# A change to a kernel

A Trainium2 kernel in raw Bass. Each change is traced through the code before it is run; then its result is given, and at the end why.

## The inputs

The reference program's inputs, by name, type and shape:

~~~text
x: float32 [32, 256, 256]
ctx_1024: float32 [32, 256, 256]
g_xattn: float32 [2]
g_ffn: float32 [2]
L0_xattn_Wq: float32 [256, 256]
L0_xattn_bq: float32 [256]
L0_xattn_Wk: float32 [256, 16]
L0_xattn_bk: float32 [16]
L0_xattn_Wv: float32 [256, 16]
L0_xattn_bv: float32 [16]
L0_xattn_Wo: float32 [256, 256]
L0_xattn_bo: float32 [256]
L0_ffn_norm1_w: float32 [256]
L0_ffn_w1: float32 [1024, 256]
L0_ffn_act_scale: float32 [1]
L0_ffn_act_bias: float32 [1]
L0_ffn_norm2_w: float32 [1024]
L0_ffn_w2: float32 [256, 1024]
L1_xattn_Wq: float32 [256, 256]
L1_xattn_Wkv: float32 [32, 256]
L1_xattn_Wc: float32 [256, 256]
L1_ffn_n1_w: float32 [256]
L1_ffn_n2_w: float32 [256]
L1_ffn_wq: float32 [256, 256]
L1_ffn_wk: float32 [256, 256]
L1_ffn_wv: float32 [256, 256]
L1_ffn_wo: float32 [256, 256]
L1_ffn_qn_w: float32 [16]
L1_ffn_kn_w: float32 [16]
L1_ffn_gate_w: float32 [4, 256]
L1_ffn_e0_up: float32 [512, 256]
L1_ffn_e0_down: float32 [256, 512]
L1_ffn_e1_w1: float32 [512, 256]
L1_ffn_e1_w2: float32 [512, 256]
L1_ffn_e1_down: float32 [256, 512]
L1_ffn_e2_l1: float32 [512, 256]
L1_ffn_e2_l2: float32 [512, 512]
L1_ffn_e2_l3: float32 [512, 512]
L1_ffn_e2_l4: float32 [256, 512]
L1_ffn_e3_down: float32 [256, 256]
L1_ffn_e3_up: float32 [512, 256]
L1_ffn_e3_out: float32 [256, 512]
~~~

## The kernel

This version passes the check below. Parts that the changes do not touch are left out, as marked.

~~~python
import concourse.bass as bass
from concourse import mybir
from contextlib import ExitStack
F32 = mybir.dt.float32
BF16 = mybir.dt.bfloat16
U32 = mybir.dt.uint32
ALU = mybir.AluOpType
ACT = mybir.ActivationFunctionType
AX = mybir.AxisListType
P = 128
B, S, D = 32, 256, 256
NT = B * S // P
H, DK = 16, 16
DC = D // P
HID1 = 1024
# ... lines 16 to 18 left out
LN_EPS, EPS_NORM, EPS_Q, EPS_RMS = 1e-5, 1e-8, 1e-5, 1.1920929e-07
RND = 12582912.0
NEG = -1e30
def sl(i, n):
    return bass.ds(i, n)
# ... lines 24 to 40 left out
class Kernel:
# ... lines 42 to 45 left out
    def build(self):
        nc = self.nc
        with ExitStack() as c:
            def sb(name, shape, dt=F32):
                return c.enter_context(nc.sbuf_tensor(name, shape, dt))
# ... lines 51 to 53 left out
            self.RRMS = sb("rrms", [P, NT])
# ... lines 55 to 61 left out
            self.PS = c.enter_context(nc.psum_tensor("psum", [P, 8, 512], F32))
# ... lines 63 to 66 left out
            with nc.sbuf_tensor("x_all", [P, NT, D], F32) as self.X:
# ... lines 68 to 73 left out
    def load_phase(self):
        nc, a = self.nc, self.a
        with ExitStack() as c:
            def sem(name):
                return c.enter_context(nc.semaphore("ld_" + name))
            x_in = [sem(f"x_in{n}") for n in range(4)]
            gates_in, ident, stats, gates = sem("gates_in"), sem("ident"), sem("stats"), sem("gates")
            marks = sem("marks")
            MARK = c.enter_context(nc.sbuf_tensor("select_column", [P, 1], F32))
            G = c.enter_context(nc.sbuf_tensor("gates_raw", [P, 4], F32))
# ... lines 84 to 122 left out
    def norm_params(self, eps, rms_eps, raw=False):
        nc = self.nc
        step, sq_in, sq_out = self.np_step, self.np_var, self.np_root
        roots_before, n_roots = self.np_roots, 1 if rms_eps is None else 2
        self.np_roots += n_roots
        V, T, R, U = (self.NORM[:, k] for k in range(4))
        st, v = self.ST, nc.vector
        def on_vector(dve):
# ... lines 131 to 142 left out
            mean, rstd, rrms = self.MEAN[:], self.RSTD[:], self.RRMS[:]
# ... lines 144 to 167 left out
    def mqa(self, kind):
# ... lines 169 to 172 left out
        with ExitStack() as c:
            def sb(name, shape, dt=F32):
                return c.enter_context(nc.sbuf_tensor(f"{L}_{name}", shape, dt))
            def sem(name):
                return c.enter_context(nc.semaphore(f"{L}_{name}"))
# ... lines 178 to 219 left out
            w_in, consts = sem("weights_in"), sem("consts")
# ... lines 221 to 224 left out
            ke_ready, qt_ready, vp_ready = sem("k_by_parity"), sem("q_by_parity"), sem("v_ones")
# ... lines 226 to 228 left out
            nm_step, rec_ready, stats = sem("neg_max_step"), sem("rec_ready"), sem("stats")
# ... lines 230 to 236 left out
            ITEMS = [x for x in ORDER if x[0] in "vTOPpN"]
            FIRST, LAST = 2, B - 4
            def there(i, x):
                if not isinstance(i, int):
                    return True
                if x == "NM1-":
                    return 0 <= i < B
                if x[-1] == "-":
                    return 1 <= i <= B
                if x[0] == "x":
                    return -1 <= i < B
                if x[0] == "t" or x in ("v0", "T0"):
                    return 0 <= i < B
                if x[0] == "s" or x in ("NM0", "NM1"):
                    return -1 <= i < B - 1
                if x == "N":
                    return -3 <= i < B - 3
                return -2 <= i < B - 2
# ... lines 255 to 263 left out
            NB = len(ITEMS)
# ... lines 265 to 283 left out
            def known(b, least):
                return not (isinstance(b, int) and b < least)
# ... lines 286 to 320 left out
                def step(s):
                    if there(s[0], "p0"):
                        ctx(at(s, 2))
                steps(sp.Fori, prologue, step, lambda s: None)
            @block.gpsimd
            def _(pool):
# ... lines 327 to 388 left out
                def bias(s):
                    b, _, _ = s
                    pool.wait_ge(xn_ready, b + 1)
                    xs = self.X[:, sl(2 * b, 2), :]
# ... lines 393 to 401 left out
                def step(s):
                    i = s[0]
                    if there(i, "s0"):
                        queries(at(s, 1))
                        ones(at(s, 1))
                    if there(i, "p0"):
                        split(at(s, 2))
                        keys(at(s, 2))
                        if not gathered:
                            bias(at(s, 2))
# ... lines 412 to 487 left out
                def step(s):
                    for x in PAIR_ACT[kind].split():
                        item(x, s)
# ... lines 491 to 495 left out
            def _(dve):
# ... lines 497 to 577 left out
                def post(s):
                    b = s[0] - 1
                    xs = self.X[:, sl(2 * b, 2), :]
# ... lines 581 to 617 left out
                def step(s):
                    for x in PAIR_DVE[kind].split():
                        item(x, s)
# ... lines 621 to 626 left out
            def _(pe):
                mm, tr = nc.tensor.matmul, nc.tensor.transpose
# ... lines 629 to 786 left out
                def step(s):
                    for x in ORDER:
                        item(x, s)
# ... lines 790 to 793 left out
    def mha(self):
        nc, a = self.nc, self.a
        norm_on_vector, norm_on_scalar = self.norm_params(LN_EPS, EPS_RMS)
        with ExitStack() as c:
            def sb(name, shape, dt=F32):
                return c.enter_context(nc.sbuf_tensor(f"d_{name}", shape, dt))
            def sem(name):
                return c.enter_context(nc.semaphore(f"d_{name}"))
# ... lines 802 to 807 left out
            SQ = sb("qk_sq", [P, 2, 2 * D])
# ... lines 809 to 830 left out
            YB = sb("y", [P, 2, D])
# ... lines 832 to 839 left out
            w_in, w_scaled, consts = sem("weights_in"), sem("w_scaled"), sem("consts")
# ... lines 841 to 843 left out
            sq_step, ms_ready, ln_ready, rt_ready = sem("sq_step"), sem("ms_ready"), sem("ln_ready"), sem("rt_ready")
            newton, qk_normed = sem("newton"), sem("qk_normed")
            split_step, ke_ready, qt_ready, vp_ready = sem("high_low"), sem("k_by_parity"), sem("q_by_parity"), sem("v_ones")
            sc_ready, sc_used = sem("scores_ready"), sem("scores_used")
            st_ready, exp_done = sem("scores_t_ready"), sem("exp_done")
            nm_step, rec_ready, stats = sem("neg_max_step"), sem("rec_ready"), sem("stats")
            xr_ready, x1_out = sem("xr_ready"), sem("x1_out")
            y_ready, y_out = sem("y_ready"), sem("y_out")
            ORDER = MHA_PE.split()
            ITEMS = [x for x in ORDER if x[0] in "vTOPpN"]
            FIRST, LAST = 2, B - 4
            EARLY = ("p0", "p1", "p2")
            def there(i, x):
                if not isinstance(i, int):
                    return True
                if x == "NM1-":
                    return 0 <= i < B
                if x[-1] == "-":
                    return 1 <= i <= B
                if x[0] == "t" or x == "v0":
                    return 0 <= i < B
                if x[0] == "x":
                    return -1 <= i < B
                if x[0] == "s" or x in ("NM0", "NM1"):
                    return -1 <= i < B - 1
                if x == "N":
                    return -4 <= i < B - 4
                if x in EARLY:
                    return -3 <= i < B - 3
                return -2 <= i < B - 2
# ... lines 874 to 883 left out
            NB = len(ITEMS)
# ... lines 885 to 903 left out
            def known(b, least):
                return not (isinstance(b, int) and b < least)
# ... lines 906 to 935 left out
                def step(s):
                    i = s[0]
                    if there(i, "PR-"):
                        store(s)
# ... lines 940 to 1008 left out
                def step(s):
                    i = s[0]
                    queries(s, 1)
                    if there(i, "s0"):
                        keys(at(s, 1), 1)
                        ones(at(s, 1))
                        queries(at(s, 1), 0)
                    if there(i, "p5"):
                        split(at(s, 2))
                        keys(at(s, 2), 0)
# ... lines 1019 to 1094 left out
                def step(s):
                    for x in MHA_ACT.split():
                        item(x, s)
# ... lines 1098 to 1102 left out
            def _(dve):
# ... lines 1104 to 1186 left out
                def post(s):
                    b = s[0] - 1
                    xs = self.X[:, sl(2 * b, 2), :]
                    dve.wait_ge(xr_ready, 2 * b + 2)
                    f = filled(dve, s, "PR-")
                    v.tensor_tensor(XR[:, :, M0:D], XR[:, :, M0:D], w_bank[f][:, 0:2 * MW].rearrange("p (t d) -> p t d", t=2), ALU.add).then_inc(free[f], 1)
# ... lines 1193 to 1195 left out
                    v.scalar_tensor_tensor(YB[:], XR[:], self.TG[:, 3:4], xs, ALU.mult, ALU.add).then_inc(y_ready, 1)
                    for t in range(2):
                        v.bn_stats(self.ST[:, sl(2 * b + t, 1), :].rearrange("p o s -> p (o s)"), XR[:, t, :]).then_inc(stats, 1)
# ... lines 1199 to 1226 left out
                def step(s):
                    for x in MHA_DVE.split():
                        item(x, s)
                def tail(s):
                    for x in ("T0-", "T1-", "PX-", "PR-"):
                        item(x, s)
                    dve.wait_ge(stats, 2 * B)
                steps(dve.Fori, prologue, step, tail)
            @block.tensor
            def _(pe):
                mm, tr = nc.tensor.matmul, nc.tensor.transpose
# ... lines 1238 to 1297 left out
                def scores_t(s, u):
                    b, j, n = s
                    m, c, r = u // 8, u // 4 % 2, u % 4
                    if u % 8 == 0:
                        pe.wait_ge(qt_ready, 6 * b + 3 * m + 3)
# ... lines 1303 to 1321 left out
                def both(s, slots):
                    runs = []
                    for u in slots:
                        if there(s[0], f"t{u}"):
                            runs.append(scores_t(s, u))
                        if there(s[0], f"s{u}"):
# ... lines 1328 to 1331 left out
                def values(s, x):
# ... lines 1333 to 1337 left out
                    for k in range(2):
                        first = k * P
                        for e in range(2):
                            for r in range(4):
                                g = 4 * half + r
                                cols = slice(512 + e * P, 512 + (e + 1) * P) if k else slice(e * S, (e + 1) * S)
                                i = mm(w_bank[f][32 * r:32 * r + 32, e * S + first:(e + 1) * S], VP[:, n, k, 2 * g + e, :], EX[:, g, cols],
                                       start=k == 0 and e == 0, stop=True, skip_group_check=True)
                    i.then_inc(full[f], 1)
                def item(x, s):
                    if not there(s[0], x):
# ... lines 1349 to 1355 left out
                    elif x in ("T0-", "T1-"):
# ... lines 1357 to 1362 left out
                        for u in range(4):
                            t_ = tr(w_bank[f][:, u * P:(u + 1) * P], OV[:, k, u * P:(u + 1) * P], self.IDF[:])
# ... lines 1365 to 1370 left out
                    elif x == "PR-":
                        evicted((s, "OT-"), s, x)
                        f = use(s, x)
                        for t in range(2):
                            for cc in range(DC):
                                t_ = mm(w_bank[f][:, t * MW:(t + 1) * MW], OT[:, cc, t * P:(t + 1) * P], Wo[:, cc], start=cc == 0, stop=cc == DC - 1)
                        t_.then_inc(full[f], 1)
                    elif x in ("NM0", "NM1-"):
# ... lines 1379 to 1381 left out
                        for u in range(4):
                            t_ = tr(w_bank_b[f][:, u * P:(u + 1) * P], NMS[:, m, u, :], self.IDB[:])
# ... lines 1384 to 1392 left out
                    item("NM0", started(-1))
                def step(s):
                    for x in ORDER:
                        item(x, s)
                def tail(s):
                    for x in ORDER:
                        if x[-1] == "-" and x != "NM1-":
                            item(x, s)
                steps(pe.Fori, prologue, step, tail)
    def bit_ffn(self):
# ... lines 1403 to 1408 stand in the diff
            def sem(name):
                return c.enter_context(nc.semaphore(f"b_{name}"))
            WF = sb("w_float", [P, 2, KH1 * HID1])
            W1 = sb("w1", [P, KH1, HID1], BF16)
            W2 = sb("w2", [P, KH2, D], BF16)
# ... lines 1414 to 1475 stand in the diff
                g.memset(ONES[:], 1.0).then_inc(ones, 1)
                g.memset(MINUS_RND[:], -RND).then_inc(ones, 1)
                pool.wait_ge(ones, 2)
            @block.scalar
            def _(act):
# ... lines 1481 to 1524 stand in the diff
                v = nc.vector
                norm_on_vector(dve)
                def setup_link(ins):
# ... lines 1528 to 1648 stand in the diff
            def _(pe):
                mm, tr = nc.tensor.matmul, nc.tensor.transpose
                pe.wait_ge(ones, 1)
                pe.wait_ge(sums, 2)
                mm(SB, ONES[:], WS[:], start=True, stop=True)
                w2_abs = R[:].rearrange("p n (k f) -> p (n k) f", f=512)
                for k in range(4):
# ... lines 1656 to 1699 stand in the diff
    def experts(self):
        nc, a = self.nc, self.a
        norm_on_vector, norm_on_scalar = self.norm_params(EPS_RMS, None, raw=True)
        NG, TG_ = NT // 4, 4
        plain = ("e3_up", "e2_l2", "e2_l3")
        blocks = {name: n for name, _, n in self.EXPERT_LAYERS}
        chunks = {name: n for name, n, _ in self.EXPERT_LAYERS}
        names = [name for name, _, _ in self.EXPERT_LAYERS]
        source = {"e2_l2": "e2_l1", "e3_up": "e3_down", "e2_l3": "e2_l2"}
        outs = [("e2_l4", "e2_l3", 2), ("e1_down", "e1_w2", 1), ("e0_down", "e0_up", 0), ("e3_out", "e3_up", 3)]
        NBLK = sum(blocks.values())
        NSPLIT = blocks["e2_l1"] + blocks["e3_down"] + blocks["e2_l2"]
        start_of, at = {}, 0
# ... lines 1713 to 1720 left out
        def known(g, least):
            return not (isinstance(g, int) and g < least)
        def more(g):
            return not (isinstance(g, int) and g == NG - 1)
        def steps(loop, step):
            for g in range(2):
                step(g, 0, g)
            with loop(1, NG // 2 - 1) as j:
# ... lines 1729 to 1732 left out
        with ExitStack() as c:
            def sb(name, shape, dt=F32):
                return c.enter_context(nc.sbuf_tensor(f"e_{name}", shape, dt))
            def sem(name):
                return c.enter_context(nc.semaphore(f"e_{name}"))
# ... lines 1738 to 1744 left out
            N2 = sb("n2", [P, DC])
            LG = sb("logits", [P, TG_, E])
            PAIRS = sb("pairs", [P, TG_, E, E])
            BEFORE = sb("before", [P, E, E])
# ... lines 1749 to 1753 left out
            XB = sb("x1", [P, TG_, D])
# ... lines 1755 to 1784 left out
            def _(sp):
                def rows_in(g):
                    sp.dma_start(XB[:], self.x1_rows[:, sl(4 * g, 4), :]).then_inc(xb_in, 16)
# ... lines 1788 to 1791 left out
                sp.dma_start(N2[:], a["E_n2"]).then_inc(const_in, 16)
                sp.dma_start(GR[:], a["E_gate"].rearrange("(c p) e -> p c e", p=P)).then_inc(const_in, 16)
                weights_in("e3_down", "e2_l1", "e3_up", "e2_l2", "e0_up", "e2_l3", "e1_w1", "e1_w2")
                def step(g, j, n):
                    if more(g):
                        sp.wait_ge(t_ready, 4 * g + 2)
                        rows_in(g + 1)
                    if known(g, 1):
                        sp.wait_ge(y_out, 16 * g)
                    sp.dma_start(Y[:], self.out_rows[:, sl(4 * g, 4), :]).then_inc(y_in, 16)
                    if isinstance(g, int) and g == 0:
                        sp.wait_ge(w_low, 2 * (len(names) - len(plain)))
                        for name, _, _ in outs:
                            sp.dma_start(WO[name], a["E_" + name][:, M0:].rearrange("(c p) h -> p c h", p=P)).then_inc(out_in, 16)
                    sp.wait_ge(o_used, 16 * g + 16)
                    sp.dma_start(self.out_rows[:, sl(4 * g, 4), :], Y[:]).then_inc(y_out, 16)
# ... lines 1808 to 1810 left out
            def _(pool):
                g = nc.gpsimd
                cn = [0]
                def const(ins):
                    cn[0] += 1
                    ins.then_inc(consts, 1)
# ... lines 1817 to 1824 left out
                for name in plain:
                    high, low = WT[name]
                    pool.wait_ge(raw_in[name], 16)
                    for cc in range(chunks[name]):
                        done += 1
                        pool.wait_ge(w_high_act, done)
                        g.tensor_tensor(low[:, cc], RAW[name][:, cc], high[:, cc].bitcast(F32), ALU.subtract).then_inc(w_low_pool, 1)
            @block.scalar
            def _(act):
                s_ = nc.scalar
                norm_on_scalar(act)
                def rows_t(g, cc):
                    act.wait_ge(t_ready, 4 * g + cc + 1)
                    s_.activation(XT[:, 0, cc], tb, ACT.Copy).then_inc(xt_high, 1)
                def logits_t(g):
                    act.wait_ge(t_ready, 4 * g + 3)
                    s_.activation(LT[:], tb, ACT.Copy).then_inc(tb_free, 1)
                def high(name):
                    act.wait_ge(raw_in[name], 16)
                    for cc in range(chunks[name]):
                        s_.activation(WT[name][0][:, cc], RAW[name][:, cc], ACT.Copy).then_inc(w_high_act, 1)
# ... lines 1846 to 1877 left out
            def _(dve):
# ... lines 1879 to 1881 left out
                def gate(ins):
                    gn[0] += 1
                    ins.then_inc(gate_step, 1)
# ... lines 1885 to 1890 left out
                def rows_low(g, cc):
                    dve.wait_ge(xt_high, 2 * g + cc + 1)
                    v.tensor_tensor(XT[:, 1, cc], tb, XT[:, 0, cc].bitcast(F32), ALU.subtract).then_inc(tb_free, 1)
# ... lines 1894 to 1896 left out
                def weights(name, done):
                    high, low = WT[name]
                    dve.wait_ge(raw_in[name], 16)
                    for cc in range(DC):
                        v.tensor_scalar(high[:, cc], RAW[name][:, cc], N2[:, cc:cc + 1], None, ALU.mult).then_inc(w_high, 1)
                    dve.wait_ge(w_high, done)
                    for cc in range(DC):
                        v.scalar_tensor_tensor(low[:, cc], RAW[name][:, cc], N2[:, cc:cc + 1], high[:, cc].bitcast(F32),
                                               ALU.mult, ALU.subtract).then_inc(w_low, 1)
# ... lines 1906 to 1995 left out
            def _(pe):
                mm = nc.tensor.matmul
# ... lines 1998 to 2106 left out
~~~

## The check

Each version is built for the chip and then run in the instruction-level simulator with its race detector on. The run must end, and the outputs must be finite and agree with the reference within bounds. A version can fail by a data race, a semaphore race, a deadlock, NaN or inf, wrong values, a read of memory that it has not written, or a refusal by the build. The simulator fills memory that was never written with NaN and refuses most reads of bytes that still belong to an earlier tile.

## Change 1, to the kernel above

~~~diff
--- before.py
+++ after.py
@@ -1403,6 +1403,8 @@
         nc, a = self.nc, self.a
         norm_on_vector, norm_on_scalar = self.norm_params(LN_EPS, EPS_NORM)
         KH1, KH2 = DC, HID1 // P
+        K = 4
+        NQ = NT // K
         with ExitStack() as c:
             def sb(name, shape, dt=F32):
                 return c.enter_context(nc.sbuf_tensor(f"b_{name}", shape, dt))
@@ -1414,62 +1416,67 @@
             N1 = sb("n1", [P, D])
             N2 = sb("n2", [P, HID1])
             AB = sb("act_scale_bias", [P, 2])
+            SIGN = sb("act_sign", [P, 1])
+            ROOT = sb("act_root", [P, 4])
+            BIAS = sb("act_bias_signed", [P, 1])
             ONES = sb("ones", [P, P])
+            MINUS_RND = sb("minus_rnd", [P, 1])
             WS = sb("w_sum", [P, 1])
             WM = sb("w_mean", [P, 2])
             WI = sb("w_scale", [P, 2])
             WG = sb("w2_mean_gate", [P, 1])
-            XB = sb("xb", [P, D])
-            QA = sb("qa", [P, D])
-            QB = sb("qb", [P, D], BF16)
-            QT = sb("qt", [P, KH1, P], BF16)
-            S1 = sb("s1", [P, 4])
-            C1 = sb("c1", [P, 2])
-            R = sb("r", [P, 2, HID1])
-            G = sb("g", [P, 2, HID1])
-            MINUS_RND = sb("minus_rnd", [P, 1])
+            XB = sb("xb", [P, K, D])
+            QA = sb("qa", [P, K, D])
+            QT = sb("qt", [P, K, KH1, P], BF16)
+            MX1 = sb("max1", [P, K])
+            S1 = sb("s1", [P, 3, K])
+            C1 = sb("c1", [P, 2, K])
+            R = sb("relu", [P, 2, HID1])
+            G = sb("g", [P, 2, K, HID1])
             SQ = sb("sq", [P, HID1])
-            S2 = sb("s2", [P, 12])
-            MSQ = sb("msq", [P, 1])
-            Y2 = sb("y2", [P, HID1])
-            Q2 = sb("q2", [P, HID1])
-            Q2B = sb("q2b", [P, HID1], BF16)
-            Q2T = sb("q2t", [P, KH2, P], BF16)
-            C2 = sb("c2", [P, 2])
+            MSQ = sb("sum_sq", [P, 2, K])
+            Y2 = sb("y2", [P, K, HID1])
+            MX2 = sb("max2", [P, K])
+            S2 = sb("s2", [P, 8, K])
+            C2 = sb("c2", [P, 2, K])
+            Q2 = sb("q2", [P, K, HID1])
+            Q2T = sb("q2t", [P, 2, KH2, P], BF16)
             PS = self.PS
-            TB = PS[:, 0, 0:P].bitcast(BF16)
+            TB = PS[:, 0, :]
             HB = [PS[:, 1 + 2 * n:3 + 2 * n, :] for n in range(2)]
-            T2B = PS[:, 5, :].bitcast(BF16)
-            YB = PS[:, 6, 0:D]
+            T2 = PS[:, 5:7, :].rearrange("p k f -> p (k f)")
+            YB = [PS[:, 7, n * D:(n + 1) * D] for n in range(2)]
             SB = PS[:, 7, 0:1]
             W2_COLS = PS[:, 1:5, :].rearrange("p k f -> p (k f)")
             w_in, ones, sums, w_sum, w_ready = sem("w_in"), sem("ones"), sem("sums"), sem("w_sum"), sem("w_ready")
-            q_ready, qt_ready, qt_evac = sem("q_ready"), sem("qt_psum"), sem("qt_sbuf")
-            h_ready, r_ready, g_ready, sq_ready = sem("h_ready"), sem("relu_ready"), sem("g_ready"), sem("sum_sq_ready")
-            ms_ready, root_ready, q2f_ready, y2_ready = sem("ms_ready"), sem("root_ready"), sem("q2_float_ready"), sem("y2_ready")
+            act_in, act_abs, act_root = sem("act_in"), sem("act_abs"), sem("act_root")
+            xb_ready, max1_ready, chain_f, qa_ready, c1_ready = sem("xb_ready"), sem("max1_ready"), sem("chain_f"), sem("qa_ready"), sem("c1_ready")
+            qt_ready, qt_evac, h_ready = sem("qt_psum"), sem("qt_sbuf"), sem("h_ready")
+            r_ready, g_ready, sq_ready = sem("relu_ready"), sem("g_ready"), sem("sum_sq_ready")
+            y2_ready, max2_ready, ms_ready, root_ready, chain_m = sem("y2_ready"), sem("max2_ready"), sem("ms_ready"), sem("root_ready"), sem("chain_m")
             q2_ready, q2t_ready, q2t_evac, y_ready, y_used = sem("q2_ready"), sem("q2t_psum"), sem("q2t_sbuf"), sem("y_ready"), sem("y_used")
-            c1_ready, front_step, back_step, stats = sem("c1_ready"), sem("front_step"), sem("back_step"), sem("stats")
+            stats = sem("stats")
             block = c.enter_context(nc.Block())
             def steps(loop, step):
-                for t in range(-2, 2):
-                    step(t, t % 2)
-                with loop(1, NT // 2 - 1) as j:
+                for p in range(-1, 2):
+                    step(p, p % 2)
+                with loop(1, NQ // 2 - 1) as j:
                     for n in range(2):
                         step(2 * j + n, n)
-                for t in range(NT - 2, NT + 2):
-                    step(t, t % 2)
-            def there(t, d):
-                return not isinstance(t, int) or 0 <= t + d < NT
+                for p in range(NQ - 2, NQ + 1):
+                    step(p, p % 2)
+            def there(p, d):
+                return not isinstance(p, int) or 0 <= p + d < NQ
             def known(t, least):
                 return not (isinstance(t, int) and t < least)
             @block.sync
             def _(sp):
+                sp.dma_start(N1[:], a["L0_ffn_norm1_w"][None, :].broadcast_to((P, D))).then_inc(act_in, 16)
                 sp.dma_start(WF[:, 0, :].rearrange("p (c h) -> p c h", c=KH1), a["B_w1"].rearrange("(c p) h -> p c h", p=P)).then_inc(w_in, 16)
                 sp.dma_start(WF[:, 1, :].rearrange("p (c h) -> p c h", c=KH2), a["B_w2"].rearrange("(c p) h -> p c h", p=P)).then_inc(w_in, 16)
-                sp.dma_start(N1[:], a["L0_ffn_norm1_w"][None, :].broadcast_to((P, D))).then_inc(w_in, 16)
-                sp.dma_start(N2[:], a["L0_ffn_norm2_w"][None, :].broadcast_to((P, HID1))).then_inc(w_in, 16)
                 sp.dma_start(AB[:, 0:1], a["L0_ffn_act_scale"][None, :].broadcast_to((P, 1))).then_inc(w_in, 16)
                 sp.dma_start(AB[:, 1:2], a["L0_ffn_act_bias"][None, :].broadcast_to((P, 1))).then_inc(w_in, 16)
+                sp.dma_start(N2[:], a["L0_ffn_norm2_w"][None, :].broadcast_to((P, HID1))).then_inc(w_in, 16)
             @block.gpsimd
             def _(pool):
                 g = nc.gpsimd
@@ -1481,44 +1488,61 @@
                 s_ = nc.scalar
                 norm_on_scalar(act)
                 act.wait_ge(ones, 2)
-                act.wait_ge(w_in, 16 * 6)
+                act.wait_ge(w_in, 16 * 5)
                 s_.activation(R[:].rearrange("p n h -> p (n h)"), WF[:, 1, :], ACT.Abs).then_inc(sums, 1)
-                def root(t):
-                    act.wait_ge(ms_ready, t + 1)
-                    s_.activation(S2[:, 1:2], S2[:, 0:1], ACT.Sqrt).then_inc(root_ready, 1)
-                def last(t):
+                act.wait_ge(act_abs, 2)
+                s_.activation(ROOT[:, 1:2], ROOT[:, 0:1], ACT.Sqrt).then_inc(act_root, 1)
+                def codes(u, pair):
+                    act.wait_ge(qt_ready, 2 * u + pair + 1)
+                    if known(u, 1):
+                        act.wait_ge(h_ready, 4 * (u - 1) + 2 * pair + 2)
+                    s_.activation(QT[:, 2 * pair:2 * pair + 2], TB.rearrange("p (k c q) -> p k c q", k=2, c=KH1), ACT.Identity,
+                                  bias=MINUS_RND[:]).then_inc(qt_evac, 1)
+                def root(p):
+                    act.wait_ge(ms_ready, p + 1)
+                    s_.activation(S2[:, 1], S2[:, 0], ACT.Sqrt).then_inc(root_ready, 1)
+                def codes2(q, k):
+                    t = 4 * q + k
                     act.wait_ge(q2t_ready, t + 1)
-                    s_.activation(Q2T[:], T2B.rearrange("p (c q) -> p c q", c=KH2), ACT.Copy).then_inc(q2t_evac, 1)
-                def relu(t, n):
-                    act.wait_ge(c1_ready, t + 1)
+                    if known(t, 2):
+                        act.wait_ge(y_ready, t - 1)
+                    s_.activation(Q2T[:, k % 2].rearrange("p c q -> p (c q)"), T2, ACT.Identity, bias=MINUS_RND[:]).then_inc(q2t_evac, 1)
+                def squares(u, n, k):
+                    t = 4 * u + k
+                    if k == 0:
+                        act.wait_ge(c1_ready, u + 1)
                     act.wait_ge(h_ready, t + 1)
                     if known(t, 2):
                         act.wait_ge(g_ready, t - 1)
-                    s_.activation(R[:, n].rearrange("p (k f) -> p k f", k=2), HB[n], ACT.Relu, scale=C1[:, n:n + 1]).then_inc(r_ready, 1)
-                def squares(t, n):
+                    s_.activation(R[:, k % 2].rearrange("p (k f) -> p k f", k=2), HB[k % 2], ACT.Relu, scale=C1[:, n, k:k + 1]).then_inc(r_ready, 1)
+                    act.wait_ge(r_ready, t + 1)
+                    if known(u, 2):
+                        act.wait_ge(y2_ready, 4 * (u - 2) + k + 1)
+                    s_.activation(G[:, n, k], R[:, k % 2], ACT.Square).then_inc(g_ready, 1)
                     act.wait_ge(g_ready, t + 1)
-                    s_.activation(SQ[:], G[:, n], ACT.Square, bias=AB[:, 1:2], accum_out=MSQ[:]).then_inc(sq_ready, 1)
-                def front(t):
-                    act.wait_ge(qt_ready, t + 1)
-                    s_.activation(QT[:], TB.rearrange("p (c q) -> p c q", c=KH1), ACT.Copy).then_inc(qt_evac, 1)
-                def middle(t):
-                    act.wait_ge(q2f_ready, t + 1)
-                    if known(t, 1):
-                        act.wait_ge(q2t_ready, t)
-                    s_.activation(Q2B[:], Q2[:], ACT.Identity, bias=MINUS_RND[:]).then_inc(q2_ready, 1)
-                def step(t, n):
-                    if there(t, 1):
-                        relu(t + 1, 1 - n)
-                    if there(t, 0):
-                        root(t)
-                    if there(t, -1):
-                        last(t - 1)
-                    if there(t, 2):
-                        front(t + 2)
-                    if there(t, 0):
-                        middle(t)
-                    if there(t, 1):
-                        squares(t + 1, 1 - n)
+                    if known(u, 2):
+                        act.wait_ge(ms_ready, u - 1)
+                    s_.activation(SQ[:], G[:, n, k], ACT.Square, bias=BIAS[:], accum_out=MSQ[:, n, k:k + 1]).then_inc(sq_ready, 1)
+                def step(p, n):
+                    if there(p, 1):
+                        codes(p + 1, 0)
+                        codes(p + 1, 1)
+                    if there(p, 0):
+                        root(p)
+                    if there(p, -1):
+                        codes2(p - 1, 0)
+                        codes2(p - 1, 1)
+                    if there(p, 1):
+                        squares(p + 1, 1 - n, 0)
+                    if there(p, -1):
+                        codes2(p - 1, 2)
+                    if there(p, 1):
+                        squares(p + 1, 1 - n, 1)
+                    if there(p, -1):
+                        codes2(p - 1, 3)
+                    if there(p, 1):
+                        squares(p + 1, 1 - n, 2)
+                        squares(p + 1, 1 - n, 3)
                 steps(act.Fori, step)
             @block.vector
             def _(dve):
@@ -1528,121 +1552,181 @@
                     self.np_steps += 1
                     ins.then_inc(self.np_step, 1)
                     dve.wait_ge(self.np_step, self.np_steps)
-                dve.wait_ge(w_in, 16 * 6)
+                NF, NM_ = 4, 10
+                def f_link(u, k, ins):
+                    ins.then_inc(chain_f, 1)
+                    dve.wait_ge(chain_f, NF * u + k)
+                def m_link(p, k, ins):
+                    ins.then_inc(chain_m, 1)
+                    dve.wait_ge(chain_m, NM_ * p + k)
+                def centred(u, k):
+                    t = 4 * u + k
+                    if known(u, 1):
+                        dve.wait_ge(qa_ready, 4 * u)
+                    v.scalar_tensor_tensor(XB[:, k], self.X[:, sl(t, 1), :].rearrange("p o d -> p (o d)"), self.MEAN[:, sl(t, 1)], N1[:],
+                                           ALU.subtract, ALU.mult).then_inc(xb_ready, 1)
+                def centred_max(u, k):
+                    dve.wait_ge(xb_ready, 4 * u + k + 1)
+                    if known(u, 1):
+                        dve.wait_ge(chain_f, NF * u)
+                    v.tensor_reduce(MX1[:, k:k + 1], XB[:, k], AX.X, ALU.max, apply_absolute_value=True).then_inc(max1_ready, 1)
+                def front(u, k):
+                    rrms = self.RRMS[:, sl(4 * u, K)]
+                    if k == 1:
+                        dve.wait_ge(max1_ready, 4 * u + 4)
+                        f_link(u, 1, v.tensor_tensor(S1[:, 0], MX1[:], rrms, ALU.mult))
+                    elif k == 2:
+                        f_link(u, 2, v.tensor_scalar(S1[:, 0], S1[:, 0], EPS_Q, None, ALU.max))
+                    elif k == 3:
+                        f_link(u, 3, v.reciprocal(S1[:, 1], S1[:, 0]))
+                    else:
+                        if known(u, 1):
+                            dve.wait_ge(qa_ready, 4 * u)
+                        f_link(u, 4, v.scalar_tensor_tensor(S1[:, 2], S1[:, 1], 127.0, rrms, ALU.mult, ALU.mult))
+                def scale1(u, n):
+                    if known(u, 2):
+                        dve.wait_ge(r_ready, 4 * (u - 2) + 4)
+                    v.tensor_scalar(C1[:, n], S1[:, 0], 1.0 / 127.0, ROOT[:, 3:4], ALU.mult, ALU.mult).then_inc(c1_ready, 1)
+                def quantise(u, k):
+                    if known(u, 1):
+                        dve.wait_ge(qt_ready, 2 * (u - 1) + k // 2 + 1)
+                    v.tensor_scalar(QA[:, k], XB[:, k], S1[:, 2, k:k + 1], RND, ALU.mult, ALU.add).then_inc(qa_ready, 1)
+                dve.wait_ge(act_in, 16)
+                for k in range(K):
+                    centred(0, k)
+                for k in range(K):
+                    centred_max(0, k)
+                for k in range(1, 5):
+                    front(0, k)
+                for k in range(K):
+                    quantise(0, k)
+                dve.wait_ge(w_in, 16 * 5)
                 v.tensor_reduce(WS[:], WF[:, 0, :], AX.X, ALU.add, apply_absolute_value=True).then_inc(sums, 1)
+                v.tensor_scalar(ROOT[:, 0:1], AB[:, 0:1], -1.0, None, ALU.mult).then_inc(act_abs, 1)
+                dve.wait_ge(act_abs, 1)
+                v.tensor_tensor(ROOT[:, 0:1], ROOT[:, 0:1], AB[:, 0:1], ALU.max).then_inc(act_abs, 1)
+                setup_link(v.tensor_scalar(SIGN[:], AB[:, 0:1], 0.0, 2.0, ALU.is_ge, ALU.mult))
+                setup_link(v.tensor_scalar(SIGN[:], SIGN[:], 1.0, None, ALU.subtract))
+                setup_link(v.tensor_scalar(BIAS[:], AB[:, 1:2], SIGN[:], None, ALU.mult))
+                setup_link(v.tensor_scalar(N2[:], N2[:], SIGN[:], None, ALU.mult))
+                dve.wait_ge(act_root, 1)
+                setup_link(v.tensor_scalar(ROOT[:, 2:3], ROOT[:, 1:2], 1e-30, None, ALU.max))
+                setup_link(v.reciprocal(ROOT[:, 3:4], ROOT[:, 2:3]))
+                setup_link(v.tensor_scalar(ROOT[:, 2:3], ROOT[:, 0:1], ROOT[:, 3:4], ROOT[:, 1:2], ALU.mult, ALU.add))
                 dve.wait_ge(w_sum, 1)
                 setup_link(v.tensor_reduce(WM[:, 1:2], W2_COLS, AX.X, ALU.add))
                 setup_link(v.tensor_copy(WM[:, 0:1], SB))
                 setup_link(v.tensor_scalar(WM[:], WM[:], 1.0 / (D * HID1), EPS_Q, ALU.mult, ALU.max))
                 setup_link(v.reciprocal(WI[:], WM[:]))
                 setup_link(v.tensor_scalar(WG[:], WM[:, 1:2], self.TG[:, 2:3], None, ALU.mult))
+                setup_link(v.tensor_scalar(ROOT[:, 3:4], ROOT[:, 2:3], 0.5, WM[:, 0:1], ALU.mult, ALU.mult))
+                scale1(0, 0)
                 for w, wq in ((0, W1), (1, W2)):
                     setup_link(v.tensor_scalar(WF[:, w, :], WF[:, w, :], WI[:, w:w + 1], RND, ALU.mult, ALU.add))
                     setup_link(v.tensor_scalar(WF[:, w, :], WF[:, w, :], RND, 1.0, ALU.subtract, ALU.min))
                     v.tensor_scalar(wq[:].rearrange("p c h -> p (c h)"), WF[:, w, :], -1.0, None, ALU.max).then_inc(w_ready, 1)
-                NF, NB = 7, 9
-                def y_update(t, n):
-                    dve.wait_ge(y_ready, t + 1)
-                    dve.wait_ge(back_step, NB * (t + 1))
+                def y2(p, n, k):
+                    t = 4 * p + k
+                    dve.wait_ge(g_ready, t + 1)
+                    if known(p, 1):
+                        dve.wait_ge(q2_ready, 4 * (p - 1) + k + 1)
+                    v.scalar_tensor_tensor(Y2[:, k], G[:, n, k], BIAS[:], N2[:], ALU.add, ALU.mult).then_inc(y2_ready, 1)
+                def y2_max(p, k):
+                    dve.wait_ge(y2_ready, 4 * p + k + 1)
+                    if known(p, 1):
+                        dve.wait_ge(chain_m, NM_ * p)
+                    v.tensor_reduce(MX2[:, k:k + 1], Y2[:, k], AX.X, ALU.max, apply_absolute_value=True).then_inc(max2_ready, 1)
+                def mean_square(p, n):
+                    dve.wait_ge(sq_ready, 4 * p + 4)
+                    if known(p, 1):
+                        dve.wait_ge(chain_m, NM_ * p)
+                    v.tensor_scalar(S2[:, 0], MSQ[:, n], 1.0 / HID1, EPS_NORM, ALU.mult, ALU.add).then_inc(ms_ready, 1)
+                def middle(p, n, k):
+                    if k == 1:
+                        dve.wait_ge(root_ready, p + 1)
+                        m_link(p, 1, v.reciprocal(S2[:, 2], S2[:, 1]))
+                    elif k == 2:
+                        m_link(p, 2, v.tensor_tensor(S2[:, 3], S2[:, 2], S2[:, 2], ALU.mult))
+                    elif k == 3:
+                        m_link(p, 3, v.tensor_tensor(S2[:, 3], S2[:, 3], S2[:, 0], ALU.mult))
+                    elif k == 4:
+                        m_link(p, 4, v.tensor_scalar(S2[:, 3], S2[:, 3], -0.5, 1.5, ALU.mult, ALU.add))
+                    elif k == 5:
+                        m_link(p, 5, v.tensor_tensor(S2[:, 4], S2[:, 3], S2[:, 2], ALU.mult))
+                    elif k == 6:
+                        dve.wait_ge(max2_ready, 4 * p + 4)
+                        m_link(p, 6, v.tensor_tensor(S2[:, 5], MX2[:], S2[:, 4], ALU.mult))
+                    elif k == 7:
+                        m_link(p, 7, v.tensor_scalar(S2[:, 5], S2[:, 5], EPS_Q, None, ALU.max))
+                    elif k == 8:
+                        m_link(p, 8, v.reciprocal(S2[:, 6], S2[:, 5]))
+                    elif k == 9:
+                        if known(p, 1):
+                            dve.wait_ge(q2_ready, 4 * p)
+                        m_link(p, 9, v.scalar_tensor_tensor(S2[:, 7], S2[:, 6], 127.0, S2[:, 4], ALU.mult, ALU.mult))
+                    else:
+                        if known(p, 2):
+                            dve.wait_ge(y_used, 4 * (p - 1))
+                        m_link(p, 10, v.tensor_scalar(C2[:, n], S2[:, 5], 1.0 / 127.0, WG[:, 0:1], ALU.mult, ALU.mult))
+                def second(p, k):
+                    t = 4 * p + k
+                    if known(p, 1):
+                        dve.wait_ge(q2t_ready, 4 * (p - 1) + k + 1)
+                    v.tensor_scalar(Q2[:, k], Y2[:, k], S2[:, 7, k:k + 1], RND, ALU.mult, ALU.add).then_inc(q2_ready, 1)
+                def y_update(q, n, k):
+                    t = 4 * q + k
+                    dve.wait_ge(y_ready, t + 2 - k % 2)
                     xs = self.X[:, sl(t, 1), :].rearrange("p o d -> p (o d)")
-                    v.scalar_tensor_tensor(xs, YB, C2[:, n:n + 1], xs, ALU.mult, ALU.add).then_inc(y_used, 1)
-                def y_stats(t):
+                    v.scalar_tensor_tensor(xs, YB[k % 2], C2[:, n, k:k + 1], xs, ALU.mult, ALU.add).then_inc(y_used, 1)
+                def y_stats(q, k):
+                    t = 4 * q + k
                     dve.wait_ge(y_used, t + 1)
                     v.bn_stats(self.ST[:, sl(t, 1), :].rearrange("p o s -> p (o s)"),
                                self.X[:, sl(t, 1), :].rearrange("p o d -> p (o d)")).then_inc(stats, 1)
-                def step(t, n):
-                    mid, fr, up, u = there(t, 0), there(t, 2), there(t, -2), t + 2
-                    def f(k, ins):
-                        ins.then_inc(front_step, 1)
-                    def f_after(k):
-                        dve.wait_ge(front_step, NF * u + k)
-                    def m(k, ins):
-                        ins.then_inc(back_step, 1)
-                    def m_after(k):
-                        dve.wait_ge(back_step, NB * t + k)
+                def step(p, n):
+                    mid, fr, up, u = there(p, 0), there(p, 2), there(p, -1), p + 2
                     if mid:
-                        dve.wait_ge(g_ready, t + 1)
-                        if known(t, 1):
-                            dve.wait_ge(q2f_ready, t)
-                        v.scalar_tensor_tensor(Y2[:], G[:, n], AB[:, 1:2], N2[:], ALU.add, ALU.mult).then_inc(y2_ready, 1)
+                        mean_square(p, n)
+                    for k in range(K):
+                        if mid:
+                            y2(p, n, k)
+                            y2_max(p, k)
+                        if up and k == 2:
+                            y_update(p - 1, 1 - n, 0)
+                            y_update(p - 1, 1 - n, 1)
+                        if up and k == 3:
+                            y_stats(p - 1, 0)
+                            y_stats(p - 1, 1)
+                    for k in range(K):
+                        if mid:
+                            middle(p, n, 2 * k + 1)
+                        if fr:
+                            centred(u, k)
+                        if mid:
+                            middle(p, n, 2 * k + 2)
+                        if fr:
+                            centred_max(u, k)
+                    if mid:
+                        middle(p, n, 9)
+                    if up:
+                        y_update(p - 1, 1 - n, 2)
+                        y_update(p - 1, 1 - n, 3)
+                    if mid:
+                        middle(p, n, 10)
+                    if up:
+                        y_stats(p - 1, 2)
+                    for k in range(K):
+                        if mid:
+                            second(p, k)
+                        if fr:
+                            front(u, k + 1)
                     if fr:
-                        if known(u, 1):
-                            dve.wait_ge(front_step, NF * u)
-                        f(1, v.tensor_scalar(XB[:], self.X[:, sl(u, 1), :].rearrange("p o d -> p (o d)"),
-                                             self.MEAN[:, sl(u, 1)], self.RRMS[:, sl(u, 1)], ALU.subtract, ALU.mult))
-                    if mid:
-                        dve.wait_ge(y2_ready, t + 1)
-                        if known(t, 1):
-                            dve.wait_ge(back_step, NB * t)
-                        m(1, v.tensor_reduce(S2[:, 2:3], Y2[:], AX.X, ALU.max, apply_absolute_value=True))
+                        scale1(u, n)
                     if up:
-                        y_update(t - 2, n)
-                    if mid:
-                        dve.wait_ge(sq_ready, t + 1)
-                        v.tensor_scalar(S2[:, 0:1], MSQ[:], 1.0 / HID1, EPS_NORM, ALU.mult, ALU.add).then_inc(ms_ready, 1)
+                        y_stats(p - 1, 3)
                     if fr:
-                        f_after(1)
-                        f(2, v.tensor_tensor(XB[:], XB[:], N1[:], ALU.mult))
-                    if fr:
-                        f_after(2)
-                        f(3, v.tensor_reduce(S1[:, 0:1], XB[:], AX.X, ALU.max, apply_absolute_value=True))
-                        f_after(3)
-                        if known(u, 1):
-                            dve.wait_ge(c1_ready, u)
-                        f(4, v.tensor_scalar(S1[:, 1:2], S1[:, 0:1], EPS_Q, None, ALU.max))
-                    if mid:
-                        dve.wait_ge(root_ready, t + 1)
-                        m(2, v.reciprocal(S2[:, 3:4], S2[:, 1:2]))
-                    if fr:
-                        f_after(4)
-                        f(5, v.reciprocal(S1[:, 3:4], S1[:, 1:2]))
-                    if mid:
-                        m_after(2)
-                        m(3, v.tensor_scalar(S2[:, 4:5], S2[:, 3:4], S2[:, 3:4], S2[:, 0:1], ALU.mult, ALU.mult))
-                    if fr:
-                        f_after(5)
-                        f(6, v.tensor_scalar(S1[:, 2:3], S1[:, 3:4], 127.0, None, ALU.mult))
-                    if mid:
-                        m_after(3)
-                        m(4, v.tensor_scalar(S2[:, 4:5], S2[:, 4:5], -0.5, 1.5, ALU.mult, ALU.add))
-                    if up:
-                        y_stats(t - 2)
-                    if fr:
-                        f_after(6)
-                        if known(u, 1):
-                            dve.wait_ge(q_ready, u)
-                        f(7, v.tensor_scalar(QA[:], XB[:], S1[:, 2:3], RND, ALU.mult, ALU.add))
-                    if mid:
-                        m_after(4)
-                        m(5, v.tensor_scalar(S2[:, 5:6], S2[:, 4:5], S2[:, 3:4], None, ALU.mult))
-                    if fr:
-                        f_after(7)
-                        if known(u, 1):
-                            dve.wait_ge(qt_ready, u)
-                        v.tensor_scalar(QB[:], QA[:], RND, None, ALU.subtract).then_inc(q_ready, 1)
-                    if mid:
-                        m_after(5)
-                        m(6, v.tensor_scalar(S2[:, 6:7], S2[:, 2:3], S2[:, 5:6], EPS_Q, ALU.mult, ALU.max))
-                    if mid:
-                        m_after(6)
-                        m(7, v.reciprocal(S2[:, 7:8], S2[:, 6:7]))
-                    if mid:
-                        m_after(7)
-                        m(8, v.tensor_scalar(S2[:, 8:9], S2[:, 7:8], 127.0, S2[:, 5:6], ALU.mult, ALU.mult))
-                    if fr:
-                        if known(u, 2):
-                            dve.wait_ge(r_ready, u - 1)
-                        v.tensor_scalar(C1[:, n:n + 1], S1[:, 1:2], 1.0 / 127.0, WM[:, 0:1], ALU.mult, ALU.mult).then_inc(c1_ready, 1)
-                    if mid:
-                        m_after(8)
-                        if known(t, 1):
-                            dve.wait_ge(q2_ready, t)
-                        v.tensor_scalar(Q2[:], Y2[:], S2[:, 8:9], RND, ALU.mult, ALU.add).then_inc(q2f_ready, 1)
-                    if mid:
-                        m(9, v.tensor_scalar(C2[:, n:n + 1], S2[:, 6:7], 1.0 / 127.0, WG[:, 0:1], ALU.mult, ALU.mult))
-                    if there(t, 1):
-                        dve.wait_ge(r_ready, t + 2)
-                        v.scalar_tensor_tensor(G[:, 1 - n], R[:, 1 - n], AB[:, 0:1], R[:, 1 - n], ALU.mult, ALU.mult).then_inc(g_ready, 1)
+                        for k in range(K):
+                            quantise(u, k)
                 steps(dve.Fori, step)
                 dve.wait_ge(stats, NT)
             @block.tensor
@@ -1656,44 +1740,62 @@
                     i = mm(PS[:, 1 + k, :], ONES[:], w2_abs[:, k], start=True, stop=True)
                 i.then_inc(w_sum, 1)
                 pe.wait_ge(w_ready, 2)
-                def front(t, n):
-                    pe.wait_ge(q_ready, t + 1)
-                    if known(t, 1):
-                        pe.wait_ge(qt_evac, t)
-                    for cc in range(KH1):
-                        i = tr(TB[:, cc * P:(cc + 1) * P], QB[:, cc * P:(cc + 1) * P], self.IDB[:])
+                def codes(u, pair):
+                    pe.wait_ge(qa_ready, 4 * u + 2 * pair + 2)
+                    if known(u, 1) or pair:
+                        pe.wait_ge(qt_evac, 2 * u + pair)
+                    for k in range(2):
+                        for cc in range(KH1):
+                            at = (2 * k + cc) * P
+                            i = tr(TB[:, at:at + P], QA[:, 2 * pair + k, cc * P:(cc + 1) * P], self.IDF[:])
                     i.then_inc(qt_ready, 1)
-                def front_product(t, n):
-                    pe.wait_ge(qt_evac, t + 1)
+                def first_product(u, k):
+                    t = 4 * u + k
+                    pe.wait_ge(qt_evac, 2 * u + k // 2 + 1)
                     if known(t, 2):
                         pe.wait_ge(r_ready, t - 1)
-                    for k in range(2):
+                    for h in range(2):
                         for cc in range(KH1):
-                            i = mm(HB[n][:, k, :], QT[:, cc], W1[:, cc, k * 512:(k + 1) * 512], start=cc == 0, stop=cc == KH1 - 1)
+                            i = mm(HB[k % 2][:, h, :], QT[:, k, cc], W1[:, cc, h * 512:(h + 1) * 512], start=cc == 0, stop=cc == KH1 - 1)
                     i.then_inc(h_ready, 1)
-                def last(t):
+                def codes2(q, k):
+                    t = 4 * q + k
                     pe.wait_ge(q2_ready, t + 1)
                     if known(t, 1):
                         pe.wait_ge(q2t_evac, t)
                     for cc in range(KH2):
-                        i = tr(T2B[:, cc * P:(cc + 1) * P], Q2B[:, cc * P:(cc + 1) * P], self.IDB[:])
+                        i = tr(T2[:, cc * P:(cc + 1) * P], Q2[:, k, cc * P:(cc + 1) * P], self.IDF[:])
                     i.then_inc(q2t_ready, 1)
-                def last_product(t):
+                def second_product(q, k):
+                    t = 4 * q + k
                     pe.wait_ge(q2t_evac, t + 1)
-                    if known(t, 1):
+                    if known(t, 2) and k % 2 == 0:
                         pe.wait_ge(y_used, t)
                     for cc in range(KH2):
-                        i = mm(YB, Q2T[:, cc], W2[:, cc], start=cc == 0, stop=cc == KH2 - 1)
+                        i = mm(YB[k % 2], Q2T[:, k % 2, cc], W2[:, cc], start=cc == 0, stop=cc == KH2 - 1)
                     i.then_inc(y_ready, 1)
-                def step(t, n):
-                    if there(t, -1):
-                        last(t - 1)
-                    if there(t, 2):
-                        front(t + 2, n)
-                    if there(t, -1):
-                        last_product(t - 1)
-                    if there(t, 2):
-                        front_product(t + 2, n)
+                def step(p, n):
+                    new, up = there(p, 1), there(p, -1)
+                    if new:
+                        codes(p + 1, 0)
+                        codes(p + 1, 1)
+                    if up:
+                        codes2(p - 1, 0)
+                    if new:
+                        first_product(p + 1, 0)
+                    if up:
+                        codes2(p - 1, 1)
+                        second_product(p - 1, 0)
+                    if new:
+                        first_product(p + 1, 1)
+                    for k in range(2, K):
+                        if up:
+                            codes2(p - 1, k)
+                            second_product(p - 1, k - 1)
+                        if new:
+                            first_product(p + 1, k)
+                    if up:
+                        second_product(p - 1, 3)
                 steps(pe.Fori, step)
     EXPERT_LAYERS = (("e3_down", DC, 2), ("e2_l1", DC, 4), ("e3_up", 2, 4), ("e2_l2", 4, 4), ("e0_up", DC, 4),
                      ("e2_l3", 4, 4), ("e1_w1", DC, 4), ("e1_w2", DC, 4))
~~~

### Trace

**1. Hunks.**
- Setup: K=4 and NQ=64/4=16 added.
- Buffers: SIGN, ROOT, BIAS, MX1, MX2 are new. XB, QA, G, Y2, Q2, S1, S2, C1, C2, MSQ grow to four tiles. QB and Q2B go.
- PSUM: TB becomes all of bank 0, T2 is banks 5-6, YB is two halves of bank 7. HB stays on banks 1-4.
- Semaphores are renamed; N1's load moves to `act_in`. `steps` runs p over groups.
- ACT: now does the squaring and both RND subtractions.
- DVE: front, middle and updates become groupwise, with chains NF=4 and NM_=10.
- PE: transposes fp32 QA and Q2 with IDF.

**2. Loop cover.** Python gives p=-1,0,1; `loop(1, 7)` gives j=1..6, so p=2..13; the tail is 14,15,16. ACT and PE take u=p+1 over 0..15. DVE takes u=p+2 from 1 to 15, and u=0 stands before the loop. q=p-1 reaches 15 at p=16. Parity: p=-1 gives n=1, so `scale1(1,1)` and `squares(0, 0, k)` agree with u%2. All 64 tiles are covered.

**3. Load counts.** `w_in` now has WF twice, AB twice and N2: five loads, and both waits are 16*5. N1 is awaited by `dve.wait_ge(act_in, 16)` before `centred(0,0)`. Every count is a full total, so no partial DMA completion is relied on.

**4. Setup of ROOT, BIAS and N2.** ROOT[0] is -a, then max(-a, a) after `act_abs` 1; ACT takes the root after 2; DVE resumes at `act_root` 1. Every later write goes through `setup_link`, which waits. ROOT[2]=|a|/root+root is twice the refined root, and 0.5·WM restores the factor. C1 thus carries sqrt|a|, so relu squared gives |a|r². With BIAS and N2 multiplied by the sign, (|a|r²+b·sign)·N2·sign equals (a·r²+b)·N2. At a=0 the 1e-30 floor avoids infinity. Values hold.

**5. Front scaling.** XB=(x-mean)·N1 without rrms; MX1·rrms restores the maximum, and S1[2]=127/s·rrms restores the code. `tr` moves RND+code as fp32, and the ACT bias MINUS_RND removes RND before bf16 receives an integer no larger than 127. IDF with an fp32 PSUM output already appears in mha's `T0-` branch, and the PSUM page says transposes write the input dtype uncast.

**6. Does S1[0] get overwritten by `front(u,1)` while `scale1(u-1)` still reads it?** The old code waited on `c1_ready`; that DVE wait is gone. Between the two, `centred(u,k)` waits `qa_ready` 4u, whose last increment comes from `quantise(u-1,3)`, issued after `scale1(u-1)`. The Trainium skill's PSUM page calls VectorE's queue strict FIFO. So a later op's completion covers the earlier read. S1[2] and MX1 have direct waits, `qa_ready` 4u and `chain_f` 4u.

**7. SQ is written by four squares in a row. Is the rewrite ordered?** Between SQ(t) and SQ(t+1), ACT issues Relu and Square, then executes `act.wait_ge(g_ready, t+1)` for its new t. That increment is from an ACT op behind SQ(t) on ScalarE's strict FIFO, so SQ(t) has ended. R[k%2] is reused under `g_ready` t-1, meaning Square t-2 has read it. The RAW pairs R to G and G to SQ have `r_ready` t+1 and `g_ready` t+1.

**8. G, MSQ, S2 across groups.** G[n,k] at u waits `y2_ready` 4(u-2)+k+1, DVE's last read; ACT's own old read precedes the Relu just awaited. MSQ waits `ms_ready` u-1, so mean_square(u-2) is done. S2[0] waits `chain_m` 10p, past links 3 and 10; root's read was covered by `root_ready`. S2[7] waits `q2_ready` 4p. C2[n] waits `y_used` 4(p-1), which is all of group p-2. Each count names the right trip.

**9. Bank 0 and QT.** PE pair 1 of u=0 waits `qt_evac` 1; u=5 pair 0 waits 10, all earlier evacuations. ACT's rewrite of QT waits `h_ready` 4(u-1)+2·pair+2, the two products that read those slots. `at=(2k+cc)*P` agrees with `(k c q)`.

**10. Bank 7: can DVE read one half while PE writes the other?** For k=0 the wait is `y_ready` t+2=4q+2; for k=1 it is t+1=4q+2; for k=2 and 3 both are 4q+4. So both halves are finished first. PE returns at k=0 only with `y_used` 4q and at k=2 with 4q+2; odd k follows on PE's in-order queue. `start` for the second half clears written bits after the first group stopped, and the PSUM page says data survive. SB is read before `w_ready` 2.

**11. Other banks.** T2 waits `q2t_evac` t. HB waits `r_ready` t-1, the Relu of t-2. W2_COLS on banks 1-4 is read through `setup_link` before `w_ready`. Q2T's half waits `y_ready` t-1. No shared bank is left unordered.

**12. Deadlock at a middle trip, p=5.** PE: codes(6) needs qa from DVE step 4; codes2(4,0); first(6,0); codes2(4,1); second(4,0); first(6,1); codes2(4,2); second(4,1); first(6,2) needs `r_ready` 25, from squares(6,0). ACT reaches that after codes(6), root(5), codes2(4,0), codes2(4,1); `g_ready` and `y2_ready` 17 come from earlier steps. ACT codes2(4,2) needs `y_ready` 17, from second(4,0), already issued. second(4,2) needs `y_used` 18; DVE gives it in step 5 after `y2` k≤2, whose G values come from ACT step 4. first(6,3) needs `r_ready` 26, from squares(6,1), which stands before ACT's codes2(4,3). DVE's `y_update(4,2)` needs `y_ready` 20, PE's last product, with nothing later in DVE required. No cycle.

**13. Edges.** p=-1: quantise(1) needs `qt_ready` 1 and 2, from PE codes(0) on qa of the prologue; PE first needs `w_ready`, already issued on DVE. p=0: scale1(2) needs `r_ready` 4, from ACT step -1. p=16: only updates of group 15; DVE then waits `stats` 64, which y_stats reaches.

**14. Remaining DVE rewrites.** Y2[k] waits `q2_ready` 4(p-1)+k+1; Q2[k] waits `q2t_ready`; QA pair waits `qt_ready` 2(u-1)+k//2+1; XB waits `qa_ready`. X tile t gets its update after `centred_max` has waited `xb_ready` t+1, the increment of centred(t), and `y_stats` waits `y_used` t+1.

**15. Space and operands.** Printed buffers: about 119 KiB with WF, W1, W2, G 32 KiB, Y2 and Q2 16 KiB each; X adds 64 KiB, about 184 KiB of roughly 208. The left-out residents cannot be added up; the shown ones are small. Pointer scalars are [P,1] fp32, matmuls are bf16 with N at most 512, and VectorE takes at most one PSUM tensor.

**16. Forecast.** No fault was found. The riskiest new access is the paired YB read in bank 7, closed by `dve.wait_ge(y_ready, t + 2 - k % 2)` with `pe.wait_ge(y_used, t)`; next is S1[0], closed by `dve.wait_ge(qa_ready, 4 * u)`. The remaining doubt is unseen memory residents. The version is expected to pass.

Verdict before the run: it passes the check (chance of passing: 86 in 100).

### Result

The version passed the check. It also gave the right result on a Trainium2 chip.

## Why change 1 passed

A near version failed with a data race:

~~~text
PsumBankConflict: PSUM bank conflict (core 0): PE WRITE(psum) and the earlier DVE READ(psum) both use PSUM bank 7, partitions 0-31, and nothing orders them: the earlier instruction is DVE instruction #1362 and engine PE is only synchronized with DVE instructions through #1357.
[cut]
~~~

From that version to this one:

~~~diff
--- before.py
+++ after.py
@@ -1676,5 +1676,5 @@
                 def y_update(q, n, k):
                     t = 4 * q + k
-                    dve.wait_ge(y_ready, t + 1)
+                    dve.wait_ge(y_ready, t + 2 - k % 2)
                     xs = self.X[:, sl(t, 1), :].rearrange("p o d -> p (o d)")
                     v.scalar_tensor_tensor(xs, YB[k % 2], C2[:, n, k:k + 1], xs, ALU.mult, ALU.add).then_inc(y_used, 1)
@@ -1692,8 +1692,10 @@
                             y2(p, n, k)
                             y2_max(p, k)
-                        if up and k:
-                            y_update(p - 1, 1 - n, k - 1)
-                        if up and k > 1:
-                            y_stats(p - 1, k - 2)
+                        if up and k == 2:
+                            y_update(p - 1, 1 - n, 0)
+                            y_update(p - 1, 1 - n, 1)
+                        if up and k == 3:
+                            y_stats(p - 1, 0)
+                            y_stats(p - 1, 1)
                     for k in range(K):
                         if mid:
@@ -1708,4 +1710,5 @@
                         middle(p, n, 9)
                     if up:
+                        y_update(p - 1, 1 - n, 2)
                         y_update(p - 1, 1 - n, 3)
                     if mid:
@@ -1767,6 +1770,6 @@
                     t = 4 * q + k
                     pe.wait_ge(q2t_evac, t + 1)
-                    if known(t, 2):
-                        pe.wait_ge(y_used, t - 1)
+                    if known(t, 2) and k % 2 == 0:
+                        pe.wait_ge(y_used, t)
                     for cc in range(KH2):
                         i = mm(YB[k % 2], Q2T[:, k % 2, cc], W2[:, cc], start=cc == 0, stop=cc == KH2 - 1)
~~~

The near version broke in bank 7, where `YB` holds two tiles in two halves. The PSUM page gives the rule: engines must be kept apart by bank × quadrant, not by address.

In the near version DVE read tile t after `dve.wait_ge(y_ready, t + 1)`. PE's product for tile t+1 waited only for `y_used` at t under `pe.wait_ge(y_used, t - 1)`, which covers updates 0 to t-1. PE could therefore write the other half while tile t was being read. The message names this: PE write, earlier DVE read, bank 7, partitions 0-31. PE was synchronized only through #1357. The lines that differ are all in `bit_ffn`, where the only other DVE read of bank 7 is the setup copy of `SB`, done before `w_ready`; so DVE #1362 is a `y_update`.

Here `t + 2 - k % 2` gives 4q+2 for k=0 and 1, and 4q+4 for k=2 and 3, so both halves are written before either is read. PE returns only at even k, with `y_used` 4q or 4q+2, when both earlier reads are done; odd k follows on PE, whose matmuls run in program order. The pass agrees.

The trace in hindsight. The forecast was right; step 10 decided it, and its counts 4q+2 and 4q+4 recount.

Step 6 is false at u=1: "issued after `scale1(u-1)`". In the prologue the four `quantise(0, k)` come before `scale1(0, 0)`, so `qa_ready` 4 does not cover that read of `S1[:, 0]`. The waits of the `setup_link` calls issued after `scale1(0, 0)` do. For u from 2 the step holds.

Step 15 is false in "matmuls are bf16": `mm(SB, ONES[:], WS[:], ...)` and the `w2_abs` products use fp32 tiles. Its 119 KiB recounts to a little under 120 KiB, which with X still gives about 184.

Step 5's "fp32 PSUM output" in `T0-` rests on the left-out dtype of `w_bank`. The build settles the space doubt of step 15.

To carry over. When a change puts two PE results in one PSUM bank for another engine to read, check that each side's wait covers every access to the bank, not only its own half; and check a peeled first trip's order apart from the loop's.
